# A change to a kernel

A Trainium2 kernel in raw Bass. Each change is traced through the code before it is run; then its result is given, and at the end why.

## The inputs

From the reference program:

~~~python
kernel_name = 'mk_cond_seq_d1_seqx_r4_3995c1'
~~~

The reference program's inputs, by name, type and shape:

~~~text
x: float32 [8, 512, 256]
cond_2048: float32 [8, 512]
mask_BxS_ff1: float32 [8, 512]
L0_cond_norm_w: float32 [256]
L0_cond_norm_b: float32 [256]
L0_cond_q_w: float32 [256, 256]
L0_cond_q_b: float32 [256]
L0_cond_k_w: float32 [256, 256]
L0_cond_k_b: float32 [256]
L0_cond_v_w: float32 [256, 256]
L0_cond_v_b: float32 [256]
L0_cond_emb_w: float32 [512, 512]
L0_cond_emb_b: float32 [512]
L0_cond_sb_norm_w: float32 [256]
L0_cond_sb_norm_b: float32 [256]
L0_cond_out_w: float32 [256, 256]
L0_cond_out_b: float32 [256]
~~~

## The kernel

This version passes the check below. Parts that the changes do not touch are left out, as marked.

~~~python
from contextlib import ExitStack
import concourse.bass as bass
from concourse import mybir
F32 = mybir.dt.float32
BF16 = mybir.dt.bfloat16
ALU = mybir.AluOpType
ACT = mybir.ActivationFunctionType
AXIS_X = mybir.AxisListType.X
P = 128
B, T, D = 8, 512, 256
HEADS = 16
HD = D // HEADS
# ... lines 13 to 15 left out
CH = T // P
KD = D // P
KE = TE // P
GH = 4
NG = HEADS // GH
GC = GH * HD
STEPS = NG * CH
UNITS = STEPS * GH
MAX_LEAD = 6
PAIRS = GH // 2
P_SLOTS = 4
ST_BANKS = 2
PARTS = 3
COPIES = PARTS + 1
HALF = P // 2
ROWS_PROD = 3 * HD
# ... lines 32 to 37 stand in the diff
V_DMAS = 2
EMB_DMAS = 9
OWN_DMAS = 6
REST_DMAS = 4
TWO_ONES = 1.0 + 0x3F80 / 2 ** 23
A, Z, AZ = (0,), (1,), (0, 1)
JOBS = {
    0: ("proj", 3, 0, Z), 1: ("outp", 1, -2, A), 2: ("outp", 1, -2, Z),
    3: ("proj", 0, 1, A), 4: ("proj", 0, 1, Z), 5: ("vproj", 0, 1, A), 6: ("vproj", 0, 1, Z),
    7: ("proj", 1, 1, A), 8: ("proj", 1, 1, Z), 9: ("vproj", 1, 1, A), 10: ("vproj", 1, 1, Z),
    11: ("proj", 2, 1, A), 12: ("proj", 2, 1, Z), 13: ("outp", 0, -1, A), 14: ("outp", 0, -1, Z),
    15: ("proj", 3, 1, A),
}
FIRST_JOBS = {1: ("xturn", 0, 1, AZ), 2: ("xturn", 1, 1, AZ), 3: ("proj", 0, 1, AZ), 5: ("vproj", 0, 1, AZ),
# ... lines 52 to 59 stand in the diff
LAST_LATE = {(2, 1): ("proj", 3, 0), (7, 2): ("hturn", 0, -1), (8, 2): ("hturn", 1, -1)}
TANH = {9: 7, 11: 10}
LAST_TANH = {7: 6, 8: 7}
# ... lines 63 to 65 left out
LATE = {(2, 1): ("proj", 3, 0), (6, 1): ("proj", 0, 1), (11, 1): ("hturn", 0, -1), (10, 1): ("proj", 1, 1),
        (12, 0): ("hturn", 1, -1), (14, 1): ("proj", 2, 1)}
LATE_0 = {**{at: of for at, of in LATE.items() if at != (2, 1)}, (3, 1): ("proj", 3, 0)}
LATE_FIRST = {(14, 1): ("proj", 2, 1)}
X_STAT = {(11, 0): (0,), (11, 2): (1,), (12, 2): (2,), (13, 1): (3,), (15, 0): (4,)}
Y_STAT = {(2, 2): (0,), (3, 0): (1,), (3, 2): (2,), (4, 0): (3, 4)}
X_STAT_FIRST = 5
# ... lines 73 to 82 stand in the diff
        return None
    kind, i, db = table[step][0:3]
    return (kind, i, b + db) + table[step][3:]
def of_loop(b, first, middle, last, second=None):
    if second is not None and isinstance(b, int) and b == 0:
        return second
    return first if isinstance(b, int) and b == -1 else last if isinstance(b, int) and b == B - 1 else middle
def wide(b, t):
    return isinstance(b, int) and b == B - 1 and t >= WIDE_STEP
def job_at(b, step):
    if step < 0:
        b, step = b - 1, step + STEPS
    return work_at(of_loop(b, FIRST_JOBS, JOBS, LAST_JOBS, JOBS_0), b, step)
def side_at(b, step):
    if step < 0:
        b, step = b - 1, step + STEPS
    return work_at(of_loop(b, {}, SIDE, LAST_SIDE, SIDE_0), b, step)
# ... lines 100 to 119 left out
def attention_layer(nc, x, cond, mask, norm_w, norm_b, q_w, q_b, k_w, k_b, v_w, v_b,
                    emb_w, emb_b, sb_w, sb_b, out_w, out_b, out):
    with ExitStack() as ctx:
        def sb(name, shape, dt=F32):
            return ctx.enter_context(nc.sbuf_tensor(name, shape, dt))
        def psum(name, shape, dt=F32):
            return ctx.enter_context(nc.psum_tensor(name, shape, dt))
        def sem(name):
            return ctx.enter_context(nc.semaphore(name))
# ... lines 129 to 132 left out
        nw_col = sb("nw_col", [P, KD])
        nb_col = sb("nb_col", [P, KD])
# ... lines 135 to 140 left out
        ident = sb("ident", [P, P])
# ... lines 142 to 166 left out
        x_norm_t = sb("x_norm_t", [P, KD, T])
        qk_full = sb("qk_full", [P, T])
        qk_rest = sb("qk_rest", [P, T])
        qk_parts = sb("qk_parts", [P, PARTS, T], BF16)
# ... lines 171 to 177 stand in the diff
        v_biased = sb("v_biased", [P, CH, GC])
        v_rows = sb("v_rows", [P, CH, HEADS, VW])
        probs = sb("probs", [P, P_SLOTS, GH, T])
        y_t = sb("y_t", [P, T])
        y_recip = sb("y_recip", [P, CH, GH])
# ... lines 183 to 193 left out
        last_warm = sb("last_warm", [P, 1])
# ... lines 195 to 197 left out
        mx_ps = [psum(f"mx_ps{i}", [P, 2, T]) for i in range(PAIRS)]
        pv_ps = psum("pv_ps", [P, T])
        job_ps = psum("job_ps", [P, T])
        qk_dram = nc.dram_tensor("qk_dram", (NG, COPIES, HD, 2 * GH, T), BF16, kind="Internal").ap()
# ... lines 202 to 212 left out
        own_filled = [sem(f"own_filled{i}") for i in range(NG)]
        rest_filled = [sem(f"rest_filled{i}") for i in range(NG)]
        max_filled = [sem(f"max_filled{i}") for i in range(NG)]
# ... lines 216 to 221 stand in the diff
        k_preset = sem("k_preset")
        tanh_ready = sem("tanh_ready")
        mask_turned = sem("mask_turned")
# ... lines 225 to 233 left out
        split_chain = sem("split_chain")
# ... lines 235 to 243 left out
        turned = {k: sem(f"{k}_done") for k in ("proj", "yturn", "cturn", "xturn", "hturn", "outp", "vproj")}
# ... lines 245 to 250 left out
        part2_ready = sem("part2_ready")
        max_split = sem("max_split")
        xt_ready = sem("xt_ready")
# ... lines 254 to 278 left out
        def emptied(kind, i, batch):
            if kind == "proj":
                return full_ready, NG * batch + i
            if kind == "yturn":
                return y_ready, NG * batch + i + 1
            of = {"xturn": xt_ready, "vproj": v_plain_ready, "hturn": h_lin_ready, "outp": out_ready}[kind]
            return of, 2 * batch + i + 1
        first_ps = {("xturn", 0): job_ps[:, :], ("xturn", 1): mx_ps[0][:, 0, :], ("proj", 0): mx_ps[0][:, 1, :],
                    ("vproj", 0): mx_ps[1][:, 0, :], ("proj", 1): mx_ps[1][:, 1, :], ("vproj", 1): job_ps[:, :],
                    ("proj", 2): st_ps[0][:, :]}
        def job_bank(kind, i, b):
            return first_ps[kind, i] if isinstance(b, int) and b == -1 else job_ps[:, :]
# ... lines 291 to 297 stand in the diff
            for back in range(t - 1, t - STEPS, -1):
                if isinstance(b, int) and b == 0 and back < 0:
                    return None
                job = job_at(b, back)
                if job and 1 in job[3]:
                    return emptied(*job[0:3])
            return None
        def run(engine, body, stop=B - 1):
# ... lines 306 to 311 left out
        last_ps = [[mx_ps[i][:, k, :] for k in range(KD)] for i in range(2)]
        last_out_ps = [st_ps[0], pv_ps, job_ps, st_ps[1]]
        late_out_ps = [job_ps, st_ps[1]]
        wide_ps = [st_ps[0][:, :], st_ps[1][:, :], mx_ps[1][:, 0, :], mx_ps[1][:, 1, :]]
# ... lines 316 to 321 left out
        def copies(i, side, own, rest):
            heads = slice(side * GH + PAIRS * own, side * GH + PAIRS * (own + 1))
            of = qk_dram[i, rest:rest + PARTS, :, heads, :].rearrange("s l h t -> l s (h t)")
            return of if side == 0 else of[:, ::-1]
        def fill_rows(engine, i, half, own):
            at = HALF * half + PARTS
            heads = slice(PAIRS * own, PAIRS * (own + 1))
            filled = own_filled[i] if half == own else rest_filled[i]
            for side, rows in enumerate((q_rows, k_rows)):
                engine.dma_start(rows[at:at + ROWS_PROD, i, heads, :].rearrange("p h t -> p (h t)"),
                                 copies(i, side, own, half != own)).then_inc(filled, 16)
        def fill_halves(engine, i, halves, n):
            engine.wait_ge(copies_saved, 16 * PARTS * (n + 1))
            for half in halves:
                fill_rows(engine, i, half, half)
            engine.wait_ge(rest_saved, 16 * (n + 1))
            for half in halves:
                fill_rows(engine, i, half, 1 - half)
        def max_row(g, part):
            return q_rows[ROW_MAX + part:ROW_MAX + part + 1, g, :, :].rearrange("p h (c t) -> p (h c) t", t=P)
        block = ctx.enter_context(nc.Block())
        @block.tensor
        def _(pe):
            def keep_warm(ps, count):
                for _ in range(count):
                    pe.matmul(ps[:, :], warm_in[:, 0:P], warm_in[:, :], start=True, stop=True)
# ... lines 348 to 351 left out
            for c in range(CH):
                mm = pe.transpose(st_ps[0][:, c * B:(c + 1) * B], mask_in[:, c * P:(c + 1) * P], ident[0:B, 0:B])
            mm.then_inc(mask_turned, 1)
            keep_warm(pv_ps, WARM_MASK)
            def turn_cond():
                pe.wait_ge(silu_ready, 1)
                for k in range(KE):
                    mm = pe.transpose(st_ps[1][:, k * B:(k + 1) * B], cond_silu[:, k * P:(k + 1) * P], ident[0:B, 0:B])
                mm.then_inc(cond_turned, 1)
            def embedding(m):
                if m == 0:
                    pe.wait_ge(cond_ready, 1)
                    pe.wait_ge(emb_loaded, EMB_DMAS * 16)
                    pe.wait_ge(*emptied("proj", 2, 1))
                if m == KD:
                    pe.wait_ge(*emptied("proj", 3, 1))
                for k in range(KE):
                    mm = pe.matmul(job_ps[:, m * B:(m + 1) * B], w_e[:, k, m * P:(m + 1) * P], cond_t[:, k, :],
                                   start=(k == 0), stop=(k == KE - 1))
                mm.then_inc(emb_ready, 1)
            def max_quad(b, t):
                for j in range(PAIRS):
                    max_pair(b, t, j)
            def max_pair(b, t, j):
                ahead = t + MAX_LEAD
                mb, step = (b, ahead) if ahead < STEPS else (b + 1, ahead - STEPS)
                if not exists(mb):
                    return
                g, c = step // CH, step % CH
                if c == 0:
                    pe.wait_ge(own_filled[g], OWN_DMAS * 16 * (mb + 1))
                first = isinstance(mb, int) and mb == 0
                if first and step == 0:
                    if j == 0:
                        pe.wait_ge(xt_ready, KD)
                        pe.wait_ge(rest_ready, 1)
                        pe.wait_ge(cond_ready, 1)
                    else:
                        pe.wait_ge(v_plain_ready, 1)
                        pe.wait_ge(part0_ready, j + 1)
# ... lines 392 to 399 stand in the diff
                for half in range(2):
                    base, h = HALF * half, PAIRS * half + j
                    pe.matmul(mx_ps[j][:, half, :], q_rows[base:base + ROWS_MX, g, h, c * P:(c + 1) * P],
                              k_rows[base:base + ROWS_MX, g, h, :], start=True, stop=True,
                              tile_position=(base, 0)).then_inc(max_ready, 1)
                if first:
                    keep_warm(pv_ps, WARM_MAX.get((step, j), 0))
            def first_score(h):
# ... lines 408 to 414 stand in the diff
                wait(pe, exp_done, h - ST_BANKS + 1)
# ... lines 416 to 424 stand in the diff
                    return
                i, d = turn_at(b, t)
                pe.wait_ge(max_done, PAIRS * CH * (NG * d + i + 1))
                pe.transpose(mx_ps[1][0:GH * CH, 0, 0:P], negmax[:, i % 2, :], ident[:, :]).then_inc(turned["cturn"], 1)
            def st_unit(b, t, h):
# ... lines 430 to 432 left out
                first = isinstance(b, int) and b == 0 and g == 0
                if c == (1 if first else 0) and h == 0:
                    pe.wait_ge(rest_filled[g], REST_DMAS * 16 * (b + 1))
                    pe.wait_ge(max_filled[g], 2 * 16 * (b + 1))
                u = GH * t + h
                if wide(b, t) and t > WIDE_STEP:
                    pe.wait_ge(exp_done, UNITS * b + u - GH + 1)
                elif wide(b, t) and h >= ST_BANKS:
                    pe.wait_ge(max_done, PAIRS * STEPS * B)
                    pe.wait_ge(max_split, NG * B)
# ... lines 443 to 446 left out
            def pv_step(b, t):
                b, t = (b, t - 1) if t else (b - 1, STEPS - 1)
# ... lines 449 to 454 left out
                pe.wait_ge(exp_done, UNITS * b + GH * (t + 1))
                for h in range(GH):
                    mm = pe.matmul(pv_ps[VW * h:VW * (h + 1), :], v_rows[:, c, g * GH + h, :], probs[:, t % P_SLOTS, h, :],
                                   start=(c == 0), stop=(c == CH - 1), tile_position=(0, VW * h), skip_group_check=True)
                mm.then_inc(pv_done, 1)
            def late_out(i, halves):
                if i == 0 and 0 in halves:
                    pe.wait_ge(h_ready, KD * (B - 1))
                    pe.wait_ge(out_ready, 2 * (B - 2))
                for c in halves:
                    tok = (2 * i + c) * P
                    for k in range(KD):
                        mm = pe.matmul(late_out_ps[i][:, c * D:(c + 1) * D], h_t[:, k, tok:tok + P], w_o[:, k, :],
                                       start=(k == 0), stop=(k == KD - 1))
                if 1 in halves:
                    mm.then_inc(turned["outp"], 1)
            def last_rows():
                keep_warm(st_ps[0], WARM_LAST)
                for half in range(2):
                    pe.wait_ge(last_norm[half], 2)
                    for k in range(KD):
                        for c in range(2):
                            mm = pe.transpose(last_ps[half][k][:, c * P:(c + 1) * P],
                                              y_norm[:, 2 * half + c, k * P:(k + 1) * P], ident[:, :])
                        mm.then_inc(last_turned, 1)
                for half in range(2):
                    if half == 1:
                        pe.wait_ge(out_ready, 2 * (B - 1))
                    for k in range(KD):
                        pe.wait_ge(last_h, KD * half + k + 1)
                        for c in range(2):
                            tok = (2 * half + c) * P
                            mm = pe.matmul(last_out_ps[2 * half + c][:, 0:D], h_t[:, k, tok:tok + P], w_o[:, k, :],
                                           start=(k == 0), stop=(k == KD - 1))
                            if k == KD - 1:
                                mm.then_inc(last_chunk, 1)
            def turn_x(ps, i, d):
                pe.wait_ge(x_norm_ready, CH * (d + 1))
# ... lines 493 to 512 stand in the diff
                        pe.wait_ge(v_loaded, V_DMAS * 16)
                    pe.wait_ge(xt_ready, KD * (d + 1))
                    for c in halves:
                        tok = (2 * i + c) * P
                        for k in range(KD):
                            mm = pe.matmul(ps[:, c * D:(c + 1) * D], x_norm_t[:, k, tok:tok + P], w_v[:, k, :],
                                           start=(k == 0), stop=(k == KD - 1))
                elif kind == "xturn":
                    turn_x(ps, i, d).then_inc(turned["xturn"], 1)
                    return
                else:
                    pe.wait_ge(h_ready, KD * (d + 1))
                    for c in halves:
                        tok = (2 * i + c) * P
                        for k in range(KD):
                            mm = pe.matmul(ps[:, c * D:(c + 1) * D], h_t[:, k, tok:tok + P], w_o[:, k, :],
                                           start=(k == 0), stop=(k == KD - 1))
                if 1 in halves:
                    mm.then_inc(turned[kind], 1)
            def side(t, b):
# ... lines 533 to 535 left out
                ps = mx_ps[0][:, 0, :]
                if isinstance(b, int):
                    for back in range(t - 1, t - STEPS, -1):
                        if side_at(b, back):
                            wait(pe, *emptied(*side_at(b, back)))
                            break
                ahead = t + MAX_LEAD
                mb, step = (b, ahead) if ahead < STEPS else (b + 1, ahead - STEPS)
                if not exists(mb):
                    mb, step = B - 1, STEPS - 1
                pe.wait_ge(max_done, PAIRS * (STEPS * mb + step) + 1)
                if kind == "yturn":
                    pe.wait_ge(yt_ready, NG * d + i + 1)
                    for c in range(CH):
                        mm = pe.transpose(ps[:, c * P:(c + 1) * P], y_t[:, c * P:(c + 1) * P], ident[:, :])
                elif kind == "xturn":
                    mm = turn_x(ps, i, d)
                else:
                    pe.wait_ge(y_norm_ready, CH * (d + 1))
                    for c in range(CH):
                        mm = pe.transpose(ps[:, c * P:(c + 1) * P], y_norm[:, c, i * P:(i + 1) * P], ident[:, :])
# ... lines 557 to 573 stand in the diff
                st_unit(0, t, 2)
# ... lines 575 to 583 stand in the diff
                if t == STEPS - 2:
                    max_turn(-1, t)
                    max_quad(-1, t)
                    first_score(0)
                    first_score(1)
                else:
                    max_pair(-1, t, 0)
                    first_score(2)
                    first_score(3)
                    max_pair(-1, t, 1)
            def body(b):
                for t in range(STEPS):
                    if isinstance(b, int) and b == 0 and t < MAX_LEAD - 2:
                        first_steps(t)
# ... lines 598 to 603 stand in the diff
                    max_turn(b, t)
                    if wide(b, t):
                        st_unit(b, t, 2)
# ... lines 607 to 612 left out
                    job(t, b)
                    if isinstance(b, int) and (b, t) in EMBEDDING:
                        embedding(EMBEDDING[b, t])
                    if last_body(b) and t == 0:
                        late_out(0, A)
                    side(t, b)
                    if last_body(b) and t == 1:
                        late_out(0, Z)
                        late_out(1, AZ)
                    if isinstance(b, int) and b == -1 and t == TURN_STEP:
                        turn_cond()
                    if isinstance(b, int) and b == -1 and t in WARM_FIRST:
                        keep_warm(pv_ps, WARM_FIRST[t])
# ... lines 626 to 629 left out
        def _(act):
            act.wait_ge(cond_loaded, 16)
            act.activation(cond_tanh[:, :], cond_in[:, :], ACT.Tanh, scale=0.5).then_inc(tanh_ready, 1)
            act.wait_ge(norm_loaded, 2 * 16)
            def exp_unit(b, t, h):
                if not exists(b):
                    return
                u = GH * t + h
                if h == 0:
                    wait(act, pv_done, STEPS * b + t - P_SLOTS + 1)
                act.wait_ge(st_ready, UNITS * b + u + 1)
                act.activation(probs[:, t % P_SLOTS, h, :], st_bank(b, t, h), ACT.Exp).then_inc(exp_done, 1)
            def read_job(b, t, half):
# ... lines 643 to 645 left out
                ps = job_bank(kind, i, b if t >= 0 else b - 1)
                if kind == "proj" and in_prologue(d, i) and i == 0:
                    if half == 0:
                        act.wait_ge(turned["proj"], 1)
                        act.activation(qk_parts[:, 0, :], ps, ACT.Identity, bias=qkb_col[:, 0:1]).then_inc(part0_ready, 1)
                elif kind == "proj" and half == 1:
# ... lines 652 to 656 left out
                    act.activation(qk_parts[:, 0, :], ps, ACT.Identity,
                                   bias=qkb_col[:, i:i + 1]).then_inc(part0_ready, 1)
                elif half == 1:
                    return
                elif kind == "proj":
                    act.wait_ge(turned["proj"], NG * d + i + 1)
                    wait(act, rest_ready, NG * d + i)
                    if in_prologue(d, i) and i == 2:
                        act.wait_ge(copies_saved, 16 * PARTS)
# ... lines 666 to 672 stand in the diff
                    wait(act, v_biased_ready, NG * d)
                    act.copy(v_plain[:, 2 * i:2 * i + 2, :], ps.rearrange("p (c f) -> p c f", f=D)
                             ).then_inc(v_plain_ready, 1)
            def read_xturn(ps, i, d):
                act.wait_ge(turned["xturn"], KD * d + i + 1)
# ... lines 678 to 689 stand in the diff
                    wait(act, h_ready, KD * d)
                    act.activation(h_lin[:, i, :], mx_ps[0][:, 0, :], ACT.Identity, bias=mod_now[:, 1, i:i + 1],
                                   scale=mod_now[:, 0, i:i + 1]).then_inc(h_lin_ready, 1)
            def tanh_of_h(b, t):
                of = of_loop(b, {}, TANH, LAST_TANH)
                if t not in of or not side_at(b, of[t]):
                    return
                _, i, d = side_at(b, of[t])
# ... lines 698 to 701 left out
                    act.wait_ge(q_preset, 3)
                    act.wait_ge(k_preset, 1)
                fill_halves(act, i, (1,), i)
# ... lines 705 to 711 stand in the diff
                    loads += [(sbw_col[:, :], sb_w.rearrange("(k p) -> p k", p=P)),
                              (sbb_col[:, :], sb_b.rearrange("(k p) -> p k", p=P)),
                              (eb_col[:, :], emb_b.rearrange("(k p) -> p k", p=P)),
                              (ob_row[:, :], out_b.rearrange("(a n) -> a n", a=1).broadcast_to((P, D))),
# ... lines 716 to 719 left out
            def yt_copy(b, t):
# ... lines 721 to 724 left out
                act.wait_ge(pv_done, STEPS * b + CH * (g + 1))
                wait(act, turned["yturn"], NG * b + g)
                act.copy(y_t[:, :], pv_ps[:, :]).then_inc(yt_ready, 1)
            def body(b):
                for t in range(STEPS):
# ... lines 730 to 745 left out
            def last_rows():
                act.activation(last_warm[:, :], eb_col[:, 0:1], ACT.Silu)
                act.wait_ge(turned["outp"], 2 * (B - 1))
                for half in range(2):
                    at = half * 2 * P
                    for k in range(KD):
                        act.wait_ge(last_turned, KD * half + k + 1)
                        act.activation(h_t[:, k, at:at + 2 * P], last_ps[half][k][:, 0:2 * P], ACT.Silu,
                                       bias=mod_full[:, 1, k, B - 1:B], scale=mod_full[:, 0, k, B - 1:B]).then_inc(last_h, 1)
# ... lines 755 to 758 left out
        def _(dve):
            dve.memset(warm_in[:, :].bitcast(F32), 0.0).then_inc(warm_ready, 1)
            dve.memset(k_rows[0:HALF + P // 4, 0:NG // 2, :, :].bitcast(F32), TWO_ONES).then_inc(k_preset, 1)
            dve.memset(k_rows[0:HALF + P // 4, NG // 2:NG - 1, :, :].bitcast(F32), TWO_ONES).then_inc(k_preset, 1)
            def mask_rows():
# ... lines 764 to 768 left out
                dve.wait_ge(turned["xturn"], KD)
                dve.tensor_scalar(x_norm_t[:, 1, :], mx_ps[0][:, 0, :], nw_col[:, 1:2], nb_col[:, 1:2],
                                  ALU.mult, ALU.add).then_inc(xt_ready, 1)
                dve.wait_ge(setup_chain, 2)
                dve.tensor_tensor(mask_rest[:, 0, :], mask_bias[:, :], mask_parts[:, 0, :], ALU.subtract).then_inc(setup_chain, 1)
# ... lines 774 to 776 left out
                dve.tensor_tensor(mask_rest[:, 1, :], mask_rest[:, 0, :], mask_parts[:, 1, :], ALU.subtract).then_inc(setup_chain, 1)
# ... lines 778 to 788 left out
            def first_parts():
                dve.wait_ge(part0_ready, 1)
                dve.wait_ge(qk_loaded, QK_DMAS * 16)
                dve.scalar_tensor_tensor(qk_rest[:, :], mx_ps[0][:, 1, :], qkb_col[:, 0:1], qk_parts[:, 0, :],
                                         ALU.add, ALU.subtract).then_inc(rest_ready, 1)
# ... lines 794 to 796 left out
                dve.tensor_tensor(qk_parts[:, 2, :], qk_rest[:, :], qk_parts[:, 1, :], ALU.subtract).then_inc(part2_ready, 1)
# ... lines 798 to 810 left out
            def max_pair(b, t, j):
                ahead = t + MAX_LEAD
                mb, step = (b, ahead) if ahead < STEPS else (b + 1, ahead - STEPS)
                if not exists(mb):
                    return
                g, c = step // CH, step % CH
                if c == 0 and j == 0:
                    wait(dve, turned["cturn"], NG * mb + g - 1)
                dve.wait_ge(max_ready, 2 * (PAIRS * (STEPS * mb + step) + j + 1))
                by_pair = negmax[:, g % 2, :].rearrange("p (a j c) -> p a j c", a=2, c=CH)
                dve.tensor_reduce(by_pair[:, :, j, c], mx_ps[j][:, :, :], AXIS_X, ALU.max, negate=True).then_inc(max_done, 1)
# ... lines 822 to 836 left out
            def split_max(b, t):
                if not turn_at(b, t):
                    return
                i, d = turn_at(b, t)
                ps, n = mx_ps[1][0:GH * CH, 0, 0:P], NG * d + i
                dve.wait_ge(turned["cturn"], n + 1)
# ... lines 843 to 852 stand in the diff
                    by_head = mx_ps[0][:, 0, :].rearrange("p (c h w) -> p c h w", h=GH, w=VW)
                    dve.wait_ge(turned["yturn"], NG * d + i + 1)
                    wait(dve, y_ready, NG * d + i)
# ... lines 856 to 858 left out
                    dve.tensor_tensor(y[:, :, i * GC:(i + 1) * GC].rearrange("p c (h l) -> p c h l", l=HD),
                                      by_head[:, :, :, 0:HD],
                                      y_recip[:, :, :].unsqueeze(3).broadcast_to((P, CH, GH, HD)),
                                      ALU.mult).then_inc(y_ready, 1)
                if job_at(b, t) and job_at(b, t)[0] == "outp" and 1 in job_at(b, t)[3]:
                    _, i, d, _ = job_at(b, t)
                    dve.wait_ge(turned["outp"], 2 * d + i + 1)
# ... lines 866 to 869 left out
            def late_job(b, t, place):
# ... lines 871 to 873 left out
                if kind == "proj":
# ... lines 875 to 878 left out
                elif kind == "hturn":
                    dve.wait_ge(h_tanh_ready, KD * d + i + 1)
                    wait(dve, turned["outp"], 2 * d)
                    dve.scalar_tensor_tensor(h_t[:, i, :], h_tanh[:, i, :], 1.0, h_lin[:, i, :], ALU.add, ALU.mult
                                             ).then_inc(h_ready, 1)
            def x_stat(d, at):
                if at == 0:
                    dve.wait_ge(x_loaded, X_DMAS * 16 * (d + 1))
                    wait(dve, x_norm_ready, CH * d)
                if at < CH:
                    stats(x_in, x_stats, at, x_bn)
                else:
                    moments(x_stats, x_mv, x_negmean, x_vareps, x_bn, x_stat_ready, d)
            def y_stat(d, at):
                if at == 0:
                    dve.wait_ge(y_ready, NG * (d + 1))
                    wait(dve, y_norm_ready, CH * d)
                if at < CH:
                    stats(y, y_stats, at, y_bn)
                else:
                    moments(y_stats, y_mv, y_negmean, y_vareps, y_bn, y_stat_ready, d)
            def stats_at(b, t, place):
                first = isinstance(b, int) and b == -1
                if exists(b + 2) and not first:
                    for at in X_STAT.get((t, place), ()):
                        x_stat(b + 2, at)
                if first and (t, place) == (X_STAT_FIRST, 0):
                    for at in range(CH + 1):
                        x_stat(1, at)
# ... lines 908 to 910 left out
            def last_stats(part):
                dve.wait_ge(y_ready, NG * (B - 1) + NG - 1 + part)
                first, stop = ((0, D - GC), (D - GC, D))[part]
                for c in range(CH):
                    dve.bn_stats(y_last_stats[:, c, part, :], y[:, c, first:stop]).then_inc(y_bn, 1)
            def late_sum(i):
                dve.wait_ge(turned["outp"], 2 * (B - 2) + i + 1)
# ... lines 918 to 921 left out
            def last_rows():
# ... lines 923 to 932 left out
                dve.wait_ge(turned["hturn"], KD * (B - 1))
# ... lines 934 to 939 left out
                dve.wait_ge(turned["xturn"], KD * B)
# ... lines 941 to 944 left out
            def body(b):
                if isinstance(b, int) and b == -1:
# ... lines 947 to 952 left out
                    dve.memset(k_rows[0:HALF + P // 4, NG - 1:NG, :, :].bitcast(F32), TWO_ONES).then_inc(k_preset, 1)
# ... lines 954 to 977 left out
        def _(pool):
            pool.memset(ident[:, :], 1.0).then_inc(pool_chain, 1)
# ... lines 980 to 985 left out
            def preset_q(first):
                groups, done = slice(first, first + 2), 3 * first // 2
                pool.memset(q_rows[0:HALF + P // 4, groups, :, :].bitcast(F32), 0.0).then_inc(q_preset, 1)
# ... lines 989 to 991 left out
                pool.memset(q_rows[HALF:HALF + P // 4, groups, PAIRS:GH, :].bitcast(F32), TWO_ONES).then_inc(q_preset, 1)
# ... lines 993 to 1005 left out
            def scale(src, dst, negmean, rstd, rstd_ready, norm_ready, d, chunks):
# ... lines 1007 to 1018 left out
            def take_rest(b, i, db):
# ... lines 1020 to 1022 left out
                if not in_prologue(b + db, i):
                    pool.wait_ge(full_ready, n)
                    wait(pool, copies_saved, 16 * PARTS * n)
                    pool.tensor_tensor(qk_parts[:, 0, :], qk_full[:, :], zero[:, :].broadcast_to((P, T)), ALU.add
# ... lines 1027 to 1030 left out
                pool.tensor_tensor(qk_rest[:, :], qk_full[:, :], qk_parts[:, 0, :], ALU.subtract).then_inc(rest_ready, 1)
            def take_part2(b, i, db):
                if not exists(b + db):
                    return
                n = NG * (b + db) + i
                pool.wait_ge(part1_ready, n + 1)
                wait(pool, rest_saved, 16 * n)
                pool.tensor_tensor(qk_parts[:, 2, :], qk_rest[:, :], qk_parts[:, 1, :], ALU.subtract).then_inc(part2_ready, 1)
            def values(b, g):
# ... lines 1040 to 1044 left out
                pool.tensor_tensor(v_biased[:, :, :], v_plain[:, :, g * GC:(g + 1) * GC],
                                   vb_row[:, g * GC:(g + 1) * GC].unsqueeze(1).broadcast_to((P, CH, GC)),
                                   ALU.add).then_inc(v_biased_ready, 1)
                pool.wait_ge(v_biased_ready, n + 1)
                wait(pool, pv_done, STEPS * (b - 1) + CH * (g + 1))
                pool.tensor_tensor(v_rows[:, :, g * GH:(g + 1) * GH, 0:HD],
                                   v_biased[:, :, :].rearrange("p c (h l) -> p c h l", l=HD),
                                   mask_now[:, :].unsqueeze(2).unsqueeze(3).broadcast_to((P, CH, GH, HD)),
                                   ALU.mult).then_inc(v_ready, 1)
            def x_norms(d, chunks):
                wait(pool, turned["xturn"], KD * d)
                root(x_vareps, x_rstd, x_stat_ready, x_rstd_ready, d)
                scale(x_in, x_norm, x_negmean, x_rstd, x_rstd_ready, x_norm_ready, d, chunks)
# ... lines 1058 to 1064 stand in the diff
                take_part2(b, 3, 0)
                values(b, 3)
                if exists(b + 1):
                    if isinstance(b, int) and b == -1:
# ... lines 1069 to 1072 left out
                if exists(b - 1):
                    if not last_body(b):
                        wait(pool, turned["hturn"], KD * (b - 1))
                        root(y_vareps, y_rstd, y_stat_ready, y_rstd_ready, b - 1)
                        scale(y, y_norm, y_negmean, y_rstd, y_rstd_ready, y_norm_ready, b - 1, CH)
                if not (isinstance(b, int) and b == -1):
                    take_rest(b, 0, 1)
                    take_part2(b, 0, 1)
# ... lines 1081 to 1086 left out
                if last_body(b):
                    pool.tensor_tensor(x_in[:, :, :], x_in[:, :, :],
                                       ob_row[:, :].unsqueeze(1).broadcast_to((P, CH, D)), ALU.add).then_inc(res_ready, 1)
                elif exists(b - 1):
                    pool.wait_ge(res_loaded, 16 * b)
                    pool.tensor_tensor(x_res[:, :, :], x_res[:, :, :],
                                       ob_row[:, :].unsqueeze(1).broadcast_to((P, CH, D)), ALU.add).then_inc(res_ready, 1)
# ... lines 1094 to 1096 left out
                take_part2(b, 1, 1)
# ... lines 1098 to 1100 left out
                    pool.tensor_copy(q_first[0:ROWS_ALL, :, :], q_rows[0:ROWS_ALL, 0, :, :]).then_inc(first_copied, 1)
                if exists(b + 1):
                    pool.wait_ge(now_ready, b + 2)
# ... lines 1104 to 1112 stand in the diff
            run(pool, body, B - 2)
        @block.sync
        def _(sp):
            def load_x(d):
                for c in range(X_DMAS):
                    sp.dma_start(x_in[:, 2 * c:2 * c + 2, :], batch_of(x_dram, d)[:, 2 * c:2 * c + 2, :]).then_inc(x_loaded, 16)
            load_x(0)
            with nc.allow_non_contiguous_dma(reason="small vectors, once"):
                for dst, src in ((nb_col, norm_b), (nw_col, norm_w)):
                    sp.dma_start(dst[:, :], src.rearrange("(k p) -> p k", p=P)).then_inc(norm_loaded, 16)
                sp.dma_start(cond_in[:, :], cond[:, :]).then_inc(cond_loaded, 16)
                sp.dma_start(mask_in[:, :], mask[:, :]).then_inc(mask_loaded, 16)
# ... lines 1125 to 1129 left out
                for dst, src in loads:
                    sp.dma_start(dst, src).then_inc(qk_loaded, 16)
                sp.dma_start(w_v[:, :, :], v_w.rearrange("(k p) n -> p k n", p=P)).then_inc(v_loaded, 16)
                sp.dma_start(vb_row[:, :], v_b.rearrange("(a n) -> a n", a=1).broadcast_to((P, D))).then_inc(v_loaded, 16)
            sp.wait_ge(x_norm_ready, CH)
            load_x(1)
            sp.wait_ge(maskp_ready, 1)
            sp.dma_start(mask_dram[:, :, :], mask_parts[:, :, :]).then_inc(mask_saved, 16)
            def spread(b, i, db):
                d, n = b + db, NG * (b + db) + i
                def save(copy, part, ready):
                    sp.wait_ge(ready, n + 1)
                    sp.dma_start(qk_dram[i, copy].rearrange("l h t -> h l t"), qk_parts[:, part, :]
                                 ).then_inc(rest_saved if copy == PARTS else copies_saved, 16)
                first = isinstance(d, int) and d == 0
# ... lines 1145 to 1147 left out
                if first and i == 2:
                    sp.wait_ge(first_copied, 1)
                place_max(b, i)
                if exists(d):
                    save(2, 1, part1_ready)
                    save(3, 2, part2_ready)
                    if first and i == 0:
                        sp.wait_ge(mask_saved, 16)
                        sp.wait_ge(q_preset, 3)
                        sp.wait_ge(k_preset, 1)
                    if first and i == 2:
                        sp.wait_ge(k_preset, 3)
                        sp.wait_ge(q_preset, 6)
                    for half in range(2):
                        sp.dma_start(k_rows[HALF * half:HALF * half + PARTS, i, PAIRS * half:PAIRS * (half + 1), :],
                                     mask_dram[bass.ds(d, 1)].rearrange("a s t -> (a s) t").unsqueeze(1).broadcast_to(
                                         (PARTS, PAIRS, T))).then_inc(own_filled[i], 16)
                if exists(d):
                    fill_halves(sp, i, range(1 if first and i < 2 else 2), n)
            def place_max(b, i):
                if not turn_at(b, TURN_OF[i]):
                    return
# ... lines 1170 to 1176 stand in the diff
                             ).then_inc(out_saved, 16)
            def body(b):
                spread(b, 3, 0)
                if exists(b - 2) and not last_body(b):
                    save_out(b - 2, 1)
                if exists(b - 1) and not last_body(b):
                    wait_apart(sp, maskp_ready, out_ready, 2 * (b - 1))
                    sp.dma_start(x_res[:, :, :], batch_of(x_dram, b - 1)).then_inc(res_loaded, 16)
                spread(b, 0, 1)
                if exists(b + 2) and not (isinstance(b, int) and b == -1):
                    wait_apart(sp, maskp_ready, x_norm_ready, CH * (b + 2))
# ... lines 1188 to 1192 left out
            run(sp, body, B - 2)
            save_out(B - 2, 0)
            save_out(B - 2, 1)
            for first, stop in ((0, 2), (2, 3)):
                sp.wait_ge(last_out, stop)
                sp.dma_start(batch_of(out_dram, B - 1)[:, first:stop, :], x_norm[:, first:stop, :]).then_inc(out_saved, 16)
            sp.wait_ge(out_saved, 2 * 16 * B + 16)
# ... lines 1200 to 1217 left out
~~~

## The check

Each version is built for the chip and then run in the instruction-level simulator with its race detector on. The run must end, and the outputs must be finite and agree with the reference within bounds. A version can fail by a data race, a semaphore race, a deadlock, NaN or inf, wrong values, a read of memory that it has not written, or a refusal by the build. The simulator fills memory that was never written with NaN and refuses most reads of bytes that still belong to an earlier tile.

## Change 1, to the kernel above

~~~diff
--- before.py
+++ after.py
@@ -32,6 +32,8 @@
 ROWS_MX = PARTS + ROWS_PROD
 ROW_MAX = ROWS_MX
 ROWS_ALL = HALF + ROWS_MX
+SECOND = P // 4
+ROWS_FIRST = SECOND + GH * CH
 VW = 32
 X_DMAS = 2
 QK_DMAS = 2 * KD + 2
@@ -52,8 +54,9 @@
               6: ("proj", 1, 1, AZ), 7: ("vproj", 1, 1, AZ), 8: ("proj", 2, 1, AZ)}
 SIDE = {0: ("xturn", 0, 1), 1: ("yturn", 3, -1), 2: ("xturn", 1, 1), 5: ("yturn", 0, 0), 7: ("hturn", 0, -1),
         9: ("yturn", 1, 0), 10: ("hturn", 1, -1), 13: ("yturn", 2, 0)}
-JOBS_0 = {**{t: of for t, of in JOBS.items() if t > 2}, 1: ("proj", 3, 0, AZ), 2: ("xturn", 0, 1, AZ)}
-SIDE_0 = {**{t: of for t, of in SIDE.items() if t > 2}, 2: ("xturn", 1, 1)}
+JOBS_0 = {**{t: of for t, of in JOBS.items() if t > 2}, 0: ("proj", 3, 0, AZ), 1: ("xturn", 0, 1, AZ),
+          2: ("xturn", 1, 1, AZ)}
+SIDE_0 = {t: of for t, of in SIDE.items() if t > 2}
 LAST_JOBS = {0: ("proj", 3, 0, Z), 1: ("outp", 1, -2, A), 2: ("outp", 1, -2, Z)}
 LAST_SIDE = {1: ("yturn", 3, -1), 5: ("yturn", 0, 0), 6: ("hturn", 0, -1), 7: ("hturn", 1, -1),
              9: ("yturn", 1, 0), 13: ("yturn", 2, 0)}
@@ -73,10 +76,9 @@
 TURN_STEP = 8
 EMBEDDING = {(0, 13): 0, (0, 14): 1, (1, 1): 2, (1, 2): 3}
 EMBEDDING_LOADS = (0, 1, 2, 3, 5, 6, 7, 9, 10)
-WARM_FIRST = {2: 3, 8: 7}
+WARM_FIRST = {2: 2, 8: 7}
 WARM_MASK = 8
-WARM_MAX = {(0, 0): 3, (0, 1): 3, (1, 0): 3, (1, 1): 3, (2, 0): 3, (2, 1): 3, (3, 0): 3, (3, 1): 6,
-            (4, 0): 3}
+WARM_MAX = {(0, 0): 3, (0, 1): 3, (2, 0): 3, (2, 1): 3, (3, 0): 3, (3, 1): 5}
 WARM_LAST = 6
 def work_at(table, b, step):
     if step not in table or not job_exists(table[step][0], b, table[step][2]):
@@ -171,7 +173,8 @@
         q_rows = sb("q_rows", [P, NG, GH, T], BF16)
         k_rows = sb("k_rows", [P, NG, GH, T], BF16)
         q_first = sb("q_first", [P, GH, T], BF16)
-        select = sb("select", [GH * CH, GH * CH], BF16)
+        select = sb("select", [HALF, GH * CH], BF16)
+        first_max = sb("first_max", [HALF, P], BF16)
         negmax = sb("negmax", [P, 2, GH * CH])
         max_parts = sb("max_parts", [GH * CH, 2, 2, P], BF16)
         v_plain = sb("v_plain", [P, CH, D])
@@ -216,6 +219,7 @@
         first_copied = sem("first_copied")
         out_saved = sem("out_saved")
         select_ready = sem("select_ready")
+        first_xt = sem("first_xt")
         warm_ready = sem("warm_ready")
         consts_ready = sem("consts_ready")
         q_preset = sem("q_preset")
@@ -291,7 +295,7 @@
         def bank_freed(t, b):
             if isinstance(b, int) and b == -1:
                 return {7: (xt_ready, KD), 8: (mask_col_ready, 1)}.get(t)
-            if isinstance(b, int) and b == 0 and t == 1:
+            if isinstance(b, int) and b == 0 and t == 0:
                 return v_plain_ready, 2
             if 0 not in job_at(b, t)[3]:
                 return None
@@ -392,8 +396,6 @@
                 wait(pe, max_done, PAIRS * (STEPS * mb + step - 1) + j + 1)
                 if j == 0 and side_at(b, t - 1):
                     wait(pe, *emptied(*side_at(b, t - 1)))
-                if j == 1 and isinstance(b, int) and (b, t) == (0, 2):
-                    pe.wait_ge(*emptied("xturn", 1, 1))
                 if j == 1 and turn_at(b, t):
                     turn, turn_b = turn_at(b, t)
                     pe.wait_ge(max_split, NG * turn_b + turn + 1)
@@ -408,7 +410,7 @@
                 if h == 0:
                     pe.wait_ge(first_copied, 1)
                     pe.wait_ge(rest_filled[0], REST_DMAS * 16)
-                    pe.wait_ge(select_ready, 1)
+                    pe.wait_ge(select_ready, 4)
                     pe.wait_ge(max_split, 1)
                     pe.wait_ge(cond_ready, 1)
                     pe.wait_ge(part0_ready, NG - 1)
@@ -416,9 +418,9 @@
                 ps = st_bank(0, 0, h)
                 pe.matmul(ps, k_rows[0:ROWS_ALL, 0, h, 0:P], q_first[0:ROWS_ALL, h, :], start=True, stop=True)
                 for c in range(CH):
-                    for part in range(2):
-                        mm = pe.matmul(ps[:, c * P:(c + 1) * P], select[:, h * CH + c:h * CH + c + 1].broadcast_to((GH * CH, P)), max_parts[:, 0, part, :],
-                                       start=False, stop=True, skip_group_check=True)
+                    row = h * CH + c
+                    mm = pe.matmul(ps[:, c * P:(c + 1) * P], select[0:ROWS_FIRST, row:row + 1].broadcast_to((ROWS_FIRST, P)),
+                                   first_max[0:ROWS_FIRST, :], start=False, stop=True, skip_group_check=True)
                 mm.then_inc(st_ready, 1)
             def max_turn(b, t):
                 if not turn_at(b, t):
@@ -493,20 +495,25 @@
                 for c in range(CH):
                     mm = pe.transpose(ps[:, c * P:(c + 1) * P], x_norm[:, c, i * P:(i + 1) * P], ident[:, :])
                 return mm
-            def job(t, b):
+            def job(t, b, part=None):
                 if not job_at(b, t):
                     return
                 kind, i, d, halves = job_at(b, t)
                 ps, freed = job_bank(kind, i, b), bank_freed(t, b)
-                if freed:
+                halves = part or halves
+                if freed and 0 in halves:
                     wait(pe, *freed)
                 if isinstance(b, int) and (b, t - 1) in EMBEDDING:
                     pe.wait_ge(setup_chain, 6 + EMBEDDING[b, t - 1] + 1)
                 if kind == "proj":
                     if isinstance(d, int) and d == 0 and i == 0:
                         pe.wait_ge(qk_loaded, QK_DMAS * 16)
-                    pe.wait_ge(xt_ready, KD * (d + 1))
+                    first = isinstance(d, int) and d == 0 and i == 0
+                    if not first:
+                        pe.wait_ge(xt_ready, KD * (d + 1))
                     for k in halves:
+                        if first:
+                            pe.wait_ge(*((first_xt, 1) if k == 0 else (xt_ready, KD)))
                         mm = pe.matmul(ps, w_qk[:, k, i, :], x_norm_t[:, k, :], start=(k == 0), stop=(k == KD - 1))
                 elif kind == "vproj":
                     if isinstance(d, int) and d == 0:
@@ -557,17 +564,15 @@
                 mm.then_inc(turned[kind], 1)
             def first_steps(t):
                 if t == 0:
-                    max_pair(0, 0, 0)
                     return
                 st_unit(0, t, 0)
                 st_unit(0, t, 1)
                 pv_step(0, t)
                 if t == 1:
+                    max_pair(0, 0, 0)
                     max_pair(0, 0, 1)
-                    max_pair(0, 1, 0)
                 elif t == 2:
-                    max_turn(0, 2)
-                    max_pair(0, 2, 0)
+                    max_pair(0, 1, 1)
                 else:
                     max_pair(0, 2, 1)
                     max_pair(0, 3, 0)
@@ -575,9 +580,10 @@
                 st_unit(0, t, 3)
                 job(t, 0)
                 if t == 1:
-                    max_pair(0, 1, 1)
+                    max_pair(0, 1, 0)
                 elif t == 2:
-                    turn_x(mx_ps[1][:, 1, :], 1, 1).then_inc(turned["xturn"], 1)
+                    max_turn(0, 2)
+                    max_pair(0, 2, 0)
                 else:
                     max_pair(0, 3, 1)
             def last_lead(t):
@@ -598,6 +604,12 @@
                         continue
                     if isinstance(b, int) and b == -1 and t >= STEPS - 2:
                         last_lead(t)
+                        continue
+                    if isinstance(b, int) and b == -1 and t == STEPS - 5:
+                        max_pair(b, t, 0)
+                        job(0, 0, A)
+                        max_pair(b, t, 1)
+                        job(0, 0, Z)
                         continue
                     st_unit(b, t, 0)
                     st_unit(b, t, 1)
@@ -666,7 +678,10 @@
                         act.copy(qk_parts[:, 1, :], qk_rest[:, :]).then_inc(part1_ready, 1)
                     act.activation(qk_full[:, :], ps, ACT.Identity, bias=qkb_col[:, i:i + 1]).then_inc(full_ready, 1)
                 elif kind == "xturn":
-                    if not (isinstance(d, int) and d == 0 and i == 1):
+                    if isinstance(d, int) and d == 0:
+                        if i == 0:
+                            read_first_xturn(ps)
+                    else:
                         read_xturn(ps, i, d)
                 elif kind == "vproj":
                     act.wait_ge(turned["vproj"], 2 * d + i + 1)
@@ -678,12 +693,16 @@
                 wait(act, turned["proj"], NG * d)
                 act.activation(x_norm_t[:, i, :], ps, ACT.Identity, bias=nb_col[:, i:i + 1],
                                scale=nw_col[:, i:i + 1]).then_inc(xt_ready, 1)
+            def read_first_xturn(ps):
+                act.wait_ge(turned["xturn"], 1)
+                act.activation(x_norm_t[:, 0, :], ps, ACT.Identity, bias=nb_col[:, 0:1], scale=nw_col[:, 0:1]).then_inc(first_xt, 1)
+                act.copy(last_warm[:, :], nb_col[:, 0:1]).then_inc(xt_ready, 1)
             def read_side(b, t):
                 if not side_at(b, t):
                     return
                 kind, i, d = side_at(b, t)
                 if kind == "xturn":
-                    read_xturn(mx_ps[1][:, 1, :] if isinstance(b, int) and b == 0 else mx_ps[0][:, 0, :], i, d)
+                    read_xturn(mx_ps[0][:, 0, :], i, d)
                 elif kind == "hturn":
                     act.wait_ge(turned["hturn"], KD * d + i + 1)
                     act.wait_ge(mod_ready, d + 1)
@@ -705,7 +724,7 @@
             def place_first_max():
                 act.wait_ge(max_split, 1)
                 act.wait_ge(first_copied, 1)
-                act.dma_start(max_row(0, 1), max_parts[:, 0, 1:2, :]).then_inc(max_filled[0], 16)
+                act.dma_start(max_row(0, 1), first_max[SECOND:SECOND + GH * CH, :].unsqueeze(1)).then_inc(max_filled[0], 16)
             def load_embedding(n):
                 with nc.allow_non_contiguous_dma(reason="small vectors, once"):
                     loads = [(w_e[:, k, :], emb_w[k * P:(k + 1) * P, :]) for k in range(KE)]
@@ -843,10 +862,14 @@
                 if not isinstance(d, int) or n >= 2:
                     lap, slot = (d, i - 2) if i >= 2 else (d - 1, i - 2 + NG)
                     dve.wait_ge(max_filled[slot], 2 * 16 * (lap + 1))
-                dve.tensor_copy(max_parts[:, i % 2, 0, :], ps).then_inc(split_chain, 1)
+                first = isinstance(d, int) and n == 0
+                if first:
+                    dve.wait_ge(select_ready, 4)
+                parts = (first_max[0:GH * CH, :], first_max[SECOND:SECOND + GH * CH, :]) if first else (
+                    max_parts[:, i % 2, 0, :], max_parts[:, i % 2, 1, :])
+                dve.tensor_copy(parts[0], ps).then_inc(split_chain, 1)
                 dve.wait_ge(split_chain, n + 1)
-                dve.tensor_tensor(max_parts[:, i % 2, 1, :], ps, max_parts[:, i % 2, 0, :],
-                                  ALU.subtract).then_inc(max_split, 1)
+                dve.tensor_tensor(parts[1], ps, parts[0], ALU.subtract).then_inc(max_split, 1)
             def read_job(b, t):
                 if side_at(b, t) and side_at(b, t)[0] == "yturn":
                     _, i, d = side_at(b, t)
@@ -1058,7 +1081,13 @@
             def body(b):
                 if isinstance(b, int) and b == -1:
                     x_norms(0, 1)
-                    pool.tensor_copy(select[:, :], ident[0:GH * CH, 0:GH * CH]).then_inc(select_ready, 1)
+                    pool.memset(first_max[:, :], 0.0).then_inc(select_ready, 1)
+                    pool.memset(select[:, :], 0.0).then_inc(select_ready, 1)
+                    pool.wait_ge(select_ready, 2)
+                    for at in (0, SECOND):
+                        rows = slice(at, at + GH * CH)
+                        pool.tensor_copy(select[rows, :], ident[rows, rows]).then_inc(select_ready, 1)
+                    pool.wait_ge(select_ready, 4)
                     presets()
                     preset_v()
                 take_rest(b, 3, 0)
@@ -1104,9 +1133,9 @@
                 values(b + 1, 0)
                 values(b + 1, 1)
                 take_rest(b, 2, 1)
+                take_part2(b, 2, 1)
                 if isinstance(b, int) and b == -1:
                     x_norms(b + 2, CH)
-                take_part2(b, 2, 1)
                 values(b + 1, 2)
                 if exists(b + 2) and not (isinstance(b, int) and b == -1):
                     x_norms(b + 2, CH)
@@ -1170,7 +1199,8 @@
                 g, d = turn_at(b, TURN_OF[i])
                 sp.wait_ge(max_split, NG * d + g + 1)
                 for part in range(1 if isinstance(d, int) and d == 0 and g == 0 else 2):
-                    sp.dma_start(max_row(g, part), max_parts[:, g % 2, part:part + 1, :]).then_inc(max_filled[g], 16)
+                    of = first_max[0:GH * CH, :].unsqueeze(1) if isinstance(d, int) and d == 0 and g == 0 else max_parts[:, g % 2, part:part + 1, :]
+                    sp.dma_start(max_row(g, part), of).then_inc(max_filled[g], 16)
             def save_out(d, i):
                 wait_apart(sp, maskp_ready, out_ready, 2 * d + i + 1)
                 sp.dma_start(batch_of(out_dram, d)[:, 2 * i:2 * i + 2, :], out_sb[:, 2 * i:2 * i + 2, :]
~~~

### Trace

1. The diff in order.
 - Constants: SECOND = 32, ROWS_FIRST = 32 + 16 = 48.
 - JOBS_0/SIDE_0: batch 0 has proj 3 at step 0, xturn 0 at 1, xturn 1 at 2 (now a job in job_ps); side xturn gone.
 - WARM_FIRST, WARM_MAX: fewer warm matmuls into pv_ps.
 - Buffers: select becomes [64, 16], first_max [64, 128] bf16 is new; semaphore first_xt is new.
 - bank_freed: the v_plain_ready 2 case moves from t = 1 to t = 0.
 - max_pair: the xturn wait for (0, 2) goes. first_score: one K = 48 matmul per chunk, waits select_ready 4.
 - job: takes `part`; proj 0 waits first_xt, then xt_ready.
 - first_steps and body: pairs move; job(0, 0) is issued in halves at b = -1, t = 11.
 - ACT: read_first_xturn, read_side, place_first_max. DVE: split_max targets first_max. Pool: two memsets, two copies; take_part2 ahead of x_norms. SP: place_max source.

2. Are first_max and select fully written before their first read? Pool clears all 64 rows of both, waits select_ready 2, then copies `ident[rows, rows]` for rows 0–15 and 32–47, reaching 4, and waits for 4. Those increments all come from Pool, so 2 means both memsets are done. The PE waits 4 before reading rows 0–47, so rows 16–31 are zeros. DVE waits 4 before writing first_max, which orders its writes after the memset. The Trainium skill's GPSIMD page warns that successive Pool instructions are no barrier between cores; the wait at 2 covers that.

3. Does the 48-row product give the right bias? Column row = h*4 + c of select has ones at rows row and 32 + row, because ident[32:48, 32:48] is an identity block. The product is hi[row] + lo[row], what the two old matmuls summed. Row 15 reads partitions 15 and 47, inside 48. `start=False` adds onto the K·Q product just started in that bank. Values agree.

4. Is the split legal? `dve.tensor_copy(parts[0], ps)` reads PSUM partitions 0–15 and writes SBUF 0–15. `dve.tensor_tensor(parts[1], ps, parts[0], ...)` has one PSUM and one SBUF input and writes from partition 32. The two-SBUF-input quadrant hazard needs two SBUF inputs; here there is one. `split_chain` n + 1 stands between the two. max_split 1 therefore covers both writes for the PE, SP and ACT. The DMA sources are [16, 1, 128], the shape of the old slice, and max_row is unchanged. For n = 2, DVE still waits max_filled[0] at 32 before max_parts slot 0.

5. Is x_norm_t[:, 0] safe when its write raises first_xt, and a later ACT copy raises xt_ready? proj 0 at b = -1 is the PE's first reader: k = 0 waits first_xt 1, k = 1 waits xt_ready 2, which needs the ACT copy and the DVE write. Every later PE reader follows that wait. vproj 1 reuses job_ps at t = 7 after it, so the activation's read is also ordered. nb_col is loaded, since ACT waits norm_loaded 32. last_warm gets its Silu write much later, after ACT has waited on turned proj, which implies the copy finished.

6. Does job(0, 0) at b = -1, t = 11 run once and in a free bank? At b = 0, t = 0 `first_steps` returns at once, so it is not repeated. job_bank("proj", 3, 0) is job_ps; half A waits v_plain_ready 2, ACT's read of vproj 1 in that bank. Half Z adds k = 1 and raises turned proj to 4. The max_pair between them writes mx_ps[1], another bank. The new branch skips st_unit and job at t = 11: FIRST_JOBS stops at 8, batch -1 has no units, and the printed first turn is t = 14. Lines 607–612 are not printed; that skip rests on the visible calls.

7. Are the banks handed on? xturn 0 at t = 1: bank_freed walks back to step 0 and gives full_ready 4·0 + 3 = 3, raised by proj 1, 2 and 3. xturn 1 at t = 2: xt_ready 2·1 + 0 + 1 = 3. proj 0 of batch 1 at t = 3: xt_ready 4. ACT's read_job reads both xturns from job_ps through read_xturn; its wait of turned proj 4 holds from step 6, and the vproj reads of x_norm_t precede that on the PE. read_side no longer reads mx_ps[1], matching SIDE_0.

8. Do the max pairs keep the order DVE counts? The last lead ends with step 5. Then t = 1 gives (0,0,0), (0,0,1), and (0,1,0) after the job; t = 2 gives (0,1,1), then max_turn and (0,2,0); t = 3 gives (0,2,1), (0,3,0), (0,3,1). That is steps 6 to 9, each j = 0 before j = 1. max_turn(0, 2) needs max_done 16, steps 0–7, all issued by then. The removed xturn wait guarded mx_ps[1][:, 1], which no xturn now uses; the max_split wait for j = 1 stays. Middle steps such as t = 8 are untouched.

9. Can the moves deadlock? Pool's take_part2 for i = 2 waits part1_ready 3, from DVE's LATE_FIRST at (14, 1), and rest_saved 32, from SP's spreads of i = 0 and 1. Neither needs x_norms(1). The PE first needs x_norm_ready 8 at b = 0, t = 1, after its t = 14 work. DVE may wait longer for step 6, now behind st_unit(0, 1, 0); that unit needs exp_done, rest_filled[0] and max_filled[0], and max_split 1 comes from DVE's earlier t = 14 split. ACT's read of job 0 needs turned proj 4 and rest_ready 3, both earlier. ACT's exact order is in lines 730–745, not printed; job t + 1 waiting on job t's read is the form earlier steps had.

10. In batch 0 the side at t = 5 finds no earlier side job and waits only on max_done, enough because only max pairs used mx_ps[0][:, 0] since the first one, which waits xt_ready 2 and so follows the read of the first xturn 1 there. Symbolic batches take the old branches through the isinstance tests. The last batch's tables are unchanged.

11. No fault is met first on the printed lines. The riskiest new access is x_norm_t[:, 0, :] with its split signalling, closed by `pe.wait_ge(*((first_xt, 1) if k == 0 else (xt_ready, KD)))`. The remaining doubt is the unseen ACT order, where a fault would be a deadlock. The forecast is a pass.

Verdict before the run: it passes the check (chance of passing: 79 in 100).

### Result

The version passed the check.

## Why change 1 passed

A near version failed with a data race:

~~~text
RaceCondition: Serialization hazard (Pool instruction with Q7 core 0 writing SBUF partitions 32-47 then Pool instruction with Q7 core 2 writing SBUF partitions 32-47): the earlier instruction is Pool instruction #18 and engine Pool is only synchronized with Pool instructions through #16 when the current instruction issues; two Q7 cores both reading, or both writing, the same 16 SBUF partitions at the same time can corrupt data and hang the Pool engine (seen on trn2 hardware). Make the Pool engine wait for the earlier instruction's completion before it issues the current one.
Earlier instruction:
[cut]
~~~

From that version to this one:

~~~diff
--- before.py
+++ after.py
@@ -1088,4 +1088,5 @@
                         rows = slice(at, at + GH * CH)
                         pool.tensor_copy(select[rows, :], ident[rows, rows]).then_inc(select_ready, 1)
+                    pool.wait_ge(select_ready, 4)
                     presets()
                     preset_v()
~~~

The near version breaks in Pool's set-up. `pool.tensor_copy(select[rows, :], ident[rows, rows])` for the second block starts at partition 32, so Q7 core 0 writes partitions 32-47. `preset_q` holds a memset of `q_rows[0:HALF + P // 4, groups, :, :]`, which starts at partition 0, so core 2 writes partitions 32-47 there. The tensors differ, but the partitions are the same.

The passing version has `pool.wait_ge(select_ready, 4)` between the copies and `presets()`. The count reaches 4 only when both memsets and both copies are complete. The near version differs by that line alone. Its message names core 0 and then core 2, both writing 32-47, with Pool synchronized only through #16 while the earlier instruction is #18. The pair is likely the second copy and the first `q_rows` memset: the wait at 2 covers the two memsets, and two copies follow it. The body of `presets` is left out.

The rule comes from the message: two cores writing the same 16 partitions need a completion wait. The GPSIMD page states the ground for it, that consecutive Pool instructions are no barrier between cores. The wait at 2 likewise separates the memset of `select`, where core 2 writes 32-47, from the second copy.

On a chip. No chip run of this version is shown, and a pass in the simulator leaves that open.

The trace in hindsight. Step 10 says that the side at t = 5 waits only on max_done; it is a yturn, so `pe.wait_ge(yt_ready, NG * d + i + 1)` follows, which leaves the conclusion about the bank as it was. Step 2 came nearest to the shown fault: "the wait at 2 covers that" is right for the two memsets before the copies, but that wait does not cover the copies before `presets()`. The trace noted that Pool waits for 4, yet tied the count 4 only to the PE's reads and DVE's writes, so the line that prevents the shown race was never given its purpose. Step 11 ranked `x_norm_t` as the riskiest access; the near run shows a break on Pool instead.

The pass settles, in the simulator, the open doubts of step 6 about lines 607–612 and of step 9 about ACT's order in lines 730–745; both steps rested partly on those left-out lines.

To carry over. When a Pool instruction with a nonzero start partition is added, map the Q7 cores from each operand's start for it and for its Pool neighbours, other tensors included, and check for a completion wait wherever two cores both read, or both write, the same 16 partitions.
